# A change to a kernel

A Trainium2 kernel in Tile for eight cores. Each change is traced through the code before it is run; then its result is given, and at the end why.

## The inputs

From the reference program:

~~~python
kernel_name = 'mk_hybrid_d1_jaxref_r8_e00b52'
~~~

The reference program's inputs, by name, type and shape, before any split over the cores:

~~~text
L0_attn_a_x: bfloat16 [8, 512, 128]
L0_attn_a_w_qkv: bfloat16 [3072, 128]
L0_attn_a_w_fproj: bfloat16 [64, 32]
L0_attn_a_b_fproj: bfloat16 [64]
L0_attn_a_w_out: bfloat16 [128, 1024]
L0_attn_a_b_out: bfloat16 [128]
L0_attn_b_wq: bfloat16 [128, 128]
L0_attn_b_bq: bfloat16 [128]
L0_attn_b_wk: bfloat16 [128, 128]
L0_attn_b_bk: bfloat16 [128]
L0_attn_b_wv: bfloat16 [128, 128]
L0_attn_b_bv: bfloat16 [128]
L0_attn_b_wo: bfloat16 [128, 128]
L0_attn_b_bo: bfloat16 [128]
L0_ffn_w1: bfloat16 [512, 128]
L0_ffn_b1: bfloat16 [512]
L0_ffn_w2: bfloat16 [128, 512]
L0_ffn_b2: bfloat16 [128]
~~~

## The kernel

This version passes the check below. Parts that the changes do not touch are left out, as marked.

~~~python
import numpy as np
import ml_dtypes
from concourse import mybir
from concourse.libnrt import PhysicalAddress
from concourse.replica_groups import get_dma_mask_from_physical, logical_to_physical_core_id
BF = mybir.dt.bfloat16
F32 = mybir.dt.float32
ACT = mybir.ActivationFunctionType
ALU = mybir.AluOpType
AX = mybir.AxisListType
def input_shard_spec():
    return {"L0_attn_a_x": (("core_a", "core_b", "hbm"), None, None)}
C_ID, C_COS, C_SIN, C_FOUR, C_KM, C_VM, C_JM, C_M4, C_E0 = 0, 128, 640, 1152, 1664, 1728, 1856, 2112, 2116
C_VM2 = 2628
C_END = 2756
R_B1, R_BO, R_B2, R_BBO, R_BQ, R_BK, R_BV, R_END = 0, 512, 640, 768, 896, 1024, 1152, 1280
def _consts():
    c = np.zeros((128, C_END), np.float64)
    c[:, C_ID:C_ID + 128] = np.eye(128)
    freqs = (10000.0 ** (-np.arange(0, 64, 2, dtype=np.float32) / np.float32(64))).astype(np.float32)
    pos = np.arange(512).astype(np.float32)[:, None]
    ang = (pos * freqs).astype(np.float32)
# ... lines 23 to 38 left out
    for t in range(4):
        for h in range(16):
            for j in range(4):
                if j > t:
                    c[:, C_JM + t * 64 + h * 4 + j] = -1e30
    for h in range(16):
        for j in range(2):
            c[h * 2 + j, C_VM2 + h * 8:C_VM2 + h * 8 + 8] = 1.0
    c[0, C_E0:C_E0 + 512] = 1.0
    for p in range(128):
        c[p, C_M4 + (p // 8) % 4] = 1.0
    return c.astype(np.float32).astype(ml_dtypes.bfloat16)
def _routes(arm):
    first, node = arm.logical - arm.logical % 8, int(arm) // 128
    phys = [logical_to_physical_core_id(first + r, node) for r in range(8)]
    masks = {r: get_dma_mask_from_physical(phys[r], phys[0]) for r in range(1, 8)}
    return PhysicalAddress.from_phys(phys[0], node_id=node), masks
ORDER = """
gelu1 x10 bnu0 agu0 epu0 ceu0 pwu0 x11 b1 slu0 cb1 bnu1 wp tru0 ctu0 agu1 wp wp wp upf00 epu1 upf02 ceu1 pwu1 upf03
gef00 upf01 ds0 chA gef03 dn00 slu1 gef02 wo dn03 gef01 tru1 dn02 ctu1 wp dn01 upf11 upf12 x20 ds1 gef11 upf10 upf13
bnb0 gef12 dn11 gef13 agb0 wp dn12 gef10 epb0 wp dn13 ceb0 pwb0 exp wp dn10 x21 slb0 bnb1 wp wp wp wp trb0 m0 ctb0
agb1 cm0 wp wp q0 epb1 ceb1 pwb1 km0 v0 cq0 mk0 k0 ckm0 cv0 xm0 late ck0 kx0 wo vm0 slb1 is0 s01 vx0 mx0 si0 m1 trb1
mk1 ie0 s00 e01 ctb1 su0 q1 rc0 k1 cq1 e00 s11 cm1 ai0 xm1 mk3 km1 at0 vm1 mk2 e11 s10 ckm1 kx1 ck1 in0 cat0 e10 s31
vx1 ir0 is1 im0 v1 e31 mx1 s30 si1 cv1 bo0 in1 ie1 cbo0 e30 rb0 s21 ir1 su1 im1 x30 wp bo1 e21 rc1 s20 x3b0 cbo1 ai1
rb1 at1 e20 x31 in3 x3b1 bng0 fs0 ir3 cat1 im3 gelu2 agg0 in2 epg0 ceg0 pwg0 bo3 ir2 im2 cbo3 chB wp ws wp bo2 rb3
slg0 cbo2 cnt x33 ccnt ws wp rb2 x3b3 bng3 x32 agg3 wp wp trg0 x3b2 epg3 bad ceg3 pwg3 ctg0 bng2 wp wp wp upg01 agg2
upg03 epg2 upg00 slg3 geg01 pwg2 upg02 ceg2 trg3 geg03 ctg3 fd1 slg2 geg00 trg2 fd3 geg02 ctg2 fd0 fd2 yv ya
""".split()
ON_ACT = """cat1 cbo2 cbo3 ck0 ckm0 cm0 cq0 ctb0 ctg0 ctu0 cv0""".split()
def kernel(tc, ins, outs):
    nc = tc.nc
    out = outs[0]
    g = lambda n: ins["L0_" + n]
    PE, V, S, G = nc.tensor, nc.vector, nc.scalar, nc.gpsimd
    EN = mybir.EngineType
    ctab = nc.inline_tensor(_consts())
    with tc.sbuf_pool(name="w", bufs=1) as wp, tc.sbuf_pool(name="rot", bufs=3) as rp, \
            tc.sbuf_pool(name="pt", bufs=2) as ptp, tc.sbuf_pool(name="sm", bufs=4) as sp, \
            tc.psum_pool(name="ps", bufs=2) as pp:
        tiles = {}
        def T(shape, dt, name):
            if name not in tiles:
                tiles[name] = wp.tile(shape, dt, name=name)
            return tiles[name]
        table = [None, None]
        def load_table(name):
            if table[1] is None:
                table[0] = S.preload_act_table_set(name).ins
            else:
                with tc.issue_after(table[1]):
                    table[0] = S.preload_act_table_set(name).ins
        def act(*a, **k):
            if table[0] is None:
                table[1] = S.activation(*a, **k).ins
            else:
                with tc.issue_after(table[0]):
                    table[1] = S.activation(*a, **k).ins
        x = T([128, 4, 128], BF, "x")
        nc.sync.dma_start(out=x[:], in_=g("attn_a_x")[0].rearrange("(t p) e -> p t e", t=4))
        c = T([128, C_END], BF, "c")
        nc.scalar.dma_start(out=c[:, 0:128], in_=ctab[:, 0:128])
        wT = T([128, 3, 1024], BF, "wT")
        for i in range(3):
            nc.sync.dma_start_transpose(out=wT[:, i:i + 1], in_=g("attn_a_w_qkv")[1024 * i:1024 * i + 1024, :])
        wf = T([64, 32], BF, "wf")
        wfT = T([33, 2, 64], BF, "wfT")
# ... lines 105 to 109 left out
        load_table("natural_log_exp_and_others")
        nc.sync.dma_start(out=c[:, C_KM:C_END], in_=ctab[:, C_KM:C_END])
        woaT = T([128, 8, 128], BF, "woaT")
        wbT = T([128, 4, 128], BF, "wbT")
        w1 = T([128, 4, 128], BF, "w1")
        nc.sync.dma_start(out=w1[:], in_=g("ffn_w1").rearrange("(b p) e -> p b e", p=128))
        w2 = T([128, 512], BF, "w2")
        nc.sync.dma_start(out=w2[:], in_=g("ffn_w2")[:, :])
        for i, n in enumerate(("wq", "wk", "wv", "wo")):
            nc.sync.dma_start_transpose(out=wbT[:, i:i + 1], in_=g("attn_b_" + n)[:, :])
        nc.sync.dma_start_transpose(out=woaT[:], in_=g("attn_a_w_out")[:, :])
        zz = T([128, 512], BF, "zz")
        V.memset(zz[:], 0.0)
# ... lines 123 to 137 left out
        for n, o, w in (("ffn_b1", R_B1, 512), ("attn_a_b_out", R_BO, 128), ("ffn_b2", R_B2, 128), ("attn_b_bo", R_BBO, 128),
                        ("attn_b_bq", R_BQ, 128), ("attn_b_bk", R_BK, 128), ("attn_b_bv", R_BV, 128)):
            nc.sync.dma_start(out=rz[0:1, o:o + w], in_=g(n)[:].unsqueeze(0))
        e0 = c[:, C_E0:C_E0 + 512]
        ident = c[:, C_ID:C_ID + 128]
        cos, sin = c[:, C_COS:C_COS + 512], c[:, C_SIN:C_SIN + 512]
        def ps(tag, dt=F32):
            n = {"s": 2048, "p": 1024, "o": 1024}[tag] // (2 if dt == F32 else 1)
            return pp.tile([128, n], dt, name=tag, tag=tag)
        def stats(xt, cs):
            st = sp.tile([128, 4, 6], F32, name="st")
            for t in cs:
                V.bn_stats(out=st[:, t], in_=xt[:, t])
            return st
        def aggregate(st, cs):
            mv = sp.tile([128, 4, 2], F32, name="mv")
            for t in cs:
                V.bn_aggr(out=mv[:, t], in_=st[:, t])
            return mv
        def apply(xn, xt, mv, rs, cs):
            for t in cs:
                V.tensor_scalar(out=xn[:, t], in0=xt[:, t], scalar1=mv[:, t, 0:1], scalar2=rs[:, t:t + 1],
                                op0=ALU.subtract, op1=ALU.mult)
        def ln_stats(xt, cs):
            mv = aggregate(stats(xt, cs), cs)
            rs = sp.tile([128, 4], F32, name="rs")
            r2 = rs[:, cs[0]:cs[-1] + 1]
            V.tensor_scalar(out=r2, in0=mv[:, cs[0]:cs[-1] + 1, 1], scalar1=1e-5, scalar2=None, op0=ALU.add)
            G.tensor_tensor(out=r2, in0=r2, in1=half[:, 0:len(cs)], op=ALU.pow)
            return mv, rs
        def ln_center(xt, name, cs, mr):
            xc = T([128, 4, 128], BF, name + "c")
            for t in cs:
                V.tensor_scalar(out=xc[:, t], in0=xt[:, t], scalar1=mr[0][:, t, 0:1], scalar2=None, op0=ALU.subtract)
        def ln_scale(name, cs, mr):
            xc, xn = T([128, 4, 128], BF, name + "c"), T([128, 4, 128], BF, name + "n")
            for t in cs:
                V.tensor_scalar(out=xn[:, t], in0=xc[:, t], scalar1=mr[1][:, t:t + 1], scalar2=None, op0=ALU.mult)
        def ln_transpose(name, h, eng):
            xn, xT = T([128, 4, 128], BF, name + "n"), T([128, 512], BF, name + "T")
            pst = ps("o", BF)
            for i in range(2):
                PE.transpose(pst[:, i * 128:(i + 1) * 128], xn[:, 2 * h + i], ident)
            copy(eng, xT[:, 256 * h:256 * h + 256], pst[:, 0:256])
            return xT
        def copy(eng, o, i):
            if eng is S:
                S.copy(out=o, in_=i)
            else:
                eng.tensor_copy(out=o, in_=i)
# ... lines 188 to 190 left out
        xn1 = T([128, 4, 128], BF, "xn1")
        oa = T([128, 8, 4, 128], BF, "oa")
        rsum = T([128, 128], F32, "rsum")
        ri_all = rsum[:, 0:64].rearrange("p (h t e) -> p h t e", t=4, e=1)
        def warm(n, tag="s", cols=512):
            for i in range(n):
                pz = ps(tag)
                PE.matmul(pz[:, 0:cols], lhsT=zz[:, 0:128], rhs=zz[:, 0:cols], start=True, stop=True)
        def rotate_w(p, eng):
            f = slice(128 * p, 128 * p + 128)
            copy(eng, wR[:, :, f].rearrange("k j (h two i) -> k j h two i", h=2, two=2),
                 wT[:, 0:2, f].rearrange("k j (h i two) -> k j h two i", h=2, two=2)[:, :, :, ::-1, :])
        rope_t = {}
        both_cos = cos.unsqueeze(1).to_broadcast([128, 2, 512])
        both_sin = sin.unsqueeze(1).to_broadcast([128, 2, 512])
        def rope_tiles(p, names):
            d = rope_t.setdefault(p, {})
            for n in names:
                d[n] = rp.tile([128, 2, 512], BF, name=n)
            return d
        def rope_end(p, eng):
            d = rope_t[p]
            qk, t1, t2 = d["qk"], d["t1"], d["t2"]
            (G if p >= 3 else V).tensor_tensor(out=qk[:, 0], in0=t1[:, 0], in1=t2[:, 0], op=ALU.add)
            eng.tensor_tensor(out=qk[:, 1], in0=t1[:, 1], in1=t2[:, 1], op=ALU.add)
        def proj(p, j, tag="p"):
            d = rope_tiles(p, ("qk", "t1", "t2")) if j == 0 else rope_t[p]
            t1, t2 = d["t1"], d["t2"]
            w = (wT if j < 2 else wR)[:, j % 2, 128 * p:128 * p + 128]
            pq = ps(tag)
            PE.matmul(pq[:, 0:512], lhsT=w, rhs=xT[:], start=True, stop=True)
            if p == 0 and j >= 2:
                S.copy(out=t2[:, j % 2], in_=pq[:, 0:512])
                V.tensor_tensor(out=t2[:, j % 2], in0=t2[:, j % 2], in1=sin, op=ALU.mult)
            else:
                V.tensor_tensor(out=(t1 if j < 2 else t2)[:, j % 2], in0=pq[:, 0:512], in1=(cos if j < 2 else sin), op=ALU.mult)
            if j < 2 and not (p == 0 and j == 1):
                G.tensor_tensor(out=t1[:, j], in0=t1[:, j], in1=fT[:], op=ALU.add)
            if p == 0 and j == 2:
                V.tensor_tensor(out=t1[:, 1], in0=t1[:, 1], in1=fT[:], op=ALU.add)
            if j == 3:
                rope_end(p, V)
        queue = [nc.sync]
        def project(p, j):
            d = rope_tiles(p, ("qs", "rt")) if j == 0 else rope_t[p]
            pq = ps("p")
            PE.matmul(pq[:], lhsT=wT[:, j, 128 * p:128 * p + 128], rhs=xT[:], start=True, stop=True)
            V.tensor_copy(out=d["qs"][:, j], in_=pq[:])
            if j == 1:
                for h in range(2):
                    for two in range(2):
                        o = 64 * h + 32 * two
                        queue[0].dma_start(out=d["rt"][o:o + 32], in_=d["qs"][64 * h + 1 - two:64 * h + 64:2])
        def rope_cos(p):
            d = rope_tiles(p, ("t1",))
            V.tensor_tensor(out=d["t1"][:], in0=d["qs"][:], in1=both_cos, op=ALU.mult)
            G.dma_start(out=d["t1"][:], in_=fT[:].unsqueeze(1).to_broadcast([128, 2, 512]), accum_op=ALU.add)
        def rope_sin(p):
            d = rope_tiles(p, ("t2", "qk"))
            V.tensor_tensor(out=d["t2"][:], in0=d["rt"][:], in1=both_sin, op=ALU.mult)
            rope_end(p, G)
        pts, pos = {}, {}
        def scores(p, jt):
            if jt == 0:
                pts[p] = ptp.tile([128, 4, 2, 512], BF, name="pt")
            qk = rope_t[p]["qk"]
            pss = ps("s")
            for h in range(2):
                r = slice(h * 64, h * 64 + 64)
                PE.matmul(pss[:, h * 512:(h + 1) * 512], lhsT=qk[r, 1, jt * 128:(jt + 1) * 128],
                          rhs=qk[r, 0], start=True, stop=True)
            act(pts[p][:, jt].rearrange("p a b -> p (a b)"), pss[:], ACT.Exp, scale=0.125)
        scaling = []
        def attend_finish(hh):
            pov = pos[hh][:, 0:260].rearrange("p (i e) -> p i e", e=65)
            V.reciprocal(out=ri_all[:, hh], in_=pov[:, :, 64:65])
            scaling.append((hh, pov))
        def attend_scale():
            for hh, pov in scaling:
                V.tensor_tensor(out=oa[:, hh // 2, :, 64 * (hh % 2):64 * (hh % 2) + 64], in0=pov[:, :, 0:64],
                                in1=ri_all[:, hh].to_broadcast([128, 4, 64]), op=ALU.mult)
            del scaling[:]
        def attend(p, h, its):
            hh = 2 * p + h
            if its[0] == 0:
                pos[hh] = ps("o")
            po = pos[hh]
            for it in its:
                for jt in range(4):
                    PE.matmul(po[:, it * 65:it * 65 + 65], lhsT=pts[p][:, jt, h, it * 128:(it + 1) * 128],
                              rhs=va[:, jt, hh], start=jt == 0, stop=jt == 3)
            if its[-1] == 3:
                attend_finish(hh)
        def attend_by_key(p, jt):
            for h in range(2):
                hh = 2 * p + h
                if jt == 0:
                    pos[hh] = ps("o")
                for it in range(4):
                    PE.matmul(pos[hh][:, it * 65:it * 65 + 65], lhsT=pts[p][:, jt, h, it * 128:(it + 1) * 128],
                              rhs=va[:, jt, hh], start=jt == 0 and it == 0, stop=jt == 3, skip_group_check=True)
                if jt == 3:
                    attend_finish(hh)
        al1 = T([128, 4], F32, "al1")
        al2 = T([128, 1], F32, "al2")
        s1 = T([128, 512], BF, "s1")
        s2 = T([128, 512], BF, "s2")
        sa, sb = T([128, 512], BF, "sa"), T([128, 512], BF, "sb")
        w1T = T([128, 512], BF, "w1T")
        w2T = T([128, 512], BF, "w2T")
        m4x = T([128, 4, 128], BF, "m4x")
        perm = T([128, 4, 96], BF, "perm")
        def late_mask():
            G.memset(perm[:].rearrange("p a b -> p (a b)"), 0.0)
            G.tensor_copy(out=perm[:, :, 32:64], in_=ident.rearrange("p (q s) -> p s q", s=4))
            G.tensor_copy(out=m4x[:], in_=c[:, C_M4:C_M4 + 4].unsqueeze(2).to_broadcast([128, 4, 128]))
        def late_w1():
            w1f = w1[:].rearrange("p a b -> p (a b)")
            V.tensor_reduce(out=al1[:], in_=w1[:], axis=AX.X, op=ALU.add, apply_absolute_value=True)
            V.tensor_scalar(out=al1[:], in0=al1[:], scalar1=1.0 / 128, scalar2=None, op0=ALU.mult)
            V.tensor_scalar(out=sa[:], in0=w1f, scalar1=0.0, scalar2=None, op0=ALU.is_gt)
            V.tensor_scalar(out=sb[:], in0=w1f, scalar1=0.0, scalar2=None, op0=ALU.is_lt)
            G.tensor_tensor(out=s1[:], in0=sa[:], in1=sb[:], op=ALU.subtract)
        def scale_w1():
            for b in range(4):
                V.tensor_scalar(out=s1[:, b * 128:(b + 1) * 128], in0=s1[:, b * 128:(b + 1) * 128],
                                scalar1=al1[:, b:b + 1], scalar2=None, op0=ALU.mult)
        def transpose_w1():
            nc.sync.dma_start_transpose(out=w1T[:].rearrange("p (a b) -> p a b", b=128), in_=s1[:])
        def transpose_w2():
            nc.sync.dma_start_transpose(out=w2T[:].rearrange("p (a b) -> p a b", b=128), in_=s2[:])
        def late_w2():
            V.tensor_reduce(out=al2[:], in_=w2[:], axis=AX.X, op=ALU.add, apply_absolute_value=True)
            V.tensor_scalar(out=al2[:], in0=al2[:], scalar1=1.0 / 512, scalar2=None, op0=ALU.mult)
            V.tensor_scalar(out=sa[:], in0=w2[:], scalar1=0.0, scalar2=al2[:], op0=ALU.is_gt, op1=ALU.mult)
            V.tensor_scalar(out=sb[:], in0=w2[:], scalar1=0.0, scalar2=al2[:], op0=ALU.is_lt, op1=ALU.mult)
            G.tensor_tensor(out=s2[:], in0=sa[:], in1=sb[:], op=ALU.subtract)
        oT = T([128, 8, 4, 128], BF, "oT")
        def o_transposes(ps_, tag="p"):
            pw_ = ps(tag, BF)
            for i, p in enumerate(ps_):
                for t in range(4):
                    k = i * 4 + t
                    PE.transpose(pw_[:, k * 128:(k + 1) * 128], oa[:, p, t], ident)
            V.tensor_copy(out=oT[:, ps_[0]:ps_[0] + len(ps_)].rearrange("p a t b -> p (a t b)"), in_=pw_[:, 0:512 * len(ps_)])
        def o_transposed(p):
            nc.sync.dma_start_transpose(out=oT[:, p], in_=oa[:, p].rearrange("p t f -> p (t f)"))
        yacc = []
        def out_start():
            del yacc[:]
            for h in range(2):
                yacc.append(ps("p"))
                for i in range(2):
                    PE.matmul(yacc[h][:, i * 128:(i + 1) * 128], lhsT=e0[:, 0:128], rhs=rz[:, R_BO:R_BO + 128],
                              start=i == 0, stop=False, skip_group_check=True)
        def out_proj(p, ts=(0, 1, 2, 3)):
            for t in ts:
                PE.matmul(yacc[t // 2][:, (t % 2) * 128:(t % 2) * 128 + 128], lhsT=oT[:, p, t], rhs=woaT[:, p],
                          start=False, stop=p == 7, skip_group_check=True)
        def vproj(t):
            pv = ps("s")
            for n in range(2):
                PE.matmul(pv[:, n * 512:(n + 1) * 512], lhsT=xT[:, t * 128:(t + 1) * 128],
                          rhs=wT[:, 2, 512 * n:512 * n + 512], start=True, stop=True)
            S.copy(out=va[:, t, :, 0:64], in_=pv[:].rearrange("p (h d) -> p h d", d=64))
        fill = {
            0: [lambda: vproj(2), lambda: rotate_w(2, G)],
            1: [lambda: vproj(3)],
            9: [lambda: o_transposed(0)],
            13: [lambda: o_transposed(1)],
            17: [lambda: o_transposed(2)],
            18: [out_start],
            20: [lambda: out_proj(0)],
            21: [lambda: o_transposed(3), lambda: out_proj(1)],
            22: [lambda: out_proj(2), late_mask],
            23: [late_w1],
            25: [lambda: o_transposed(4), scale_w1, lambda: out_proj(3)],
            26: [transpose_w1, late_w2],
            27: [lambda: G.memset(every[:].rearrange("p h r e -> p (h r e)").bitcast(F32), 0.0)],
            28: [lambda: out_proj(4)],
            29: [lambda: o_transposed(5), transpose_w2],
            30: [lambda: o_transposed(6)],
        }
        for i in range(2):
            fill[i].insert(0, lambda j=i: proj(1, 2 + j))
        for i in range(4):
            fill.setdefault(2 + i, []).insert(0, lambda j=i: proj(2, j))
        for p in range(3, 8):
            for step, f in ((4 * p - 12, lambda p=p: project(p, 0)), (4 * p - 11, lambda p=p: project(p, 1)),
                            (4 * p - 10, lambda p=p: rope_cos(p)), (4 * p - 6, lambda p=p: rope_sin(p))):
                fill.setdefault(step, []).insert(0, f)
        ALL = {EN.PE, EN.DVE, EN.Activation, EN.Pool}
        with tc.manual_schedule(engines=ALL | {EN.SP}):
            warm(6)
            mv = aggregate(stats(x, range(4)), range(4))
            lv = sp.tile([128, 4], F32, name="lv")
            rs = sp.tile([128, 4], F32, name="rs")
# ... lines 388 to 393 left out
            rotate_w(0, S)
            warm(3)
            pst = ps("o", BF)
            for t in range(4):
# ... lines 398 to 402 left out
            rotate_w(1, G)
            proj(0, 0)
            proj(0, 1)
            proj(0, 2, "s")
            proj(0, 3, "s")
            vproj(0)
            proj(1, 0)
            vproj(1)
            proj(1, 1)
            for i in range(32):
                p, j = i // 4, i % 4
                scores(p, j)
                if 1 <= p < 7:
                    attend(p - 1, j // 2, ((0, 1), (2, 3))[j % 2])
                elif p == 7 and j < 2:
                    attend(6, j, (0, 1, 2, 3))
                elif p == 7:
                    attend_by_key(7, j - 2)
                for k, f in enumerate(fill.get(i, ())):
                    f()
                    if k == 0:
                        attend_scale()
                attend_scale()
            attend_by_key(7, 2)
            out_proj(5)
            attend_by_key(7, 3)
            out_proj(6)
            for h in range(2):
                ts = slice(2 * h, 2 * h + 2)
                for hh, pov in scaling:
                    V.tensor_tensor(out=oa[:, 7, ts, 64 * (hh % 2):64 * (hh % 2) + 64], in0=pov[:, ts, 0:64],
                                    in1=ri_all[:, hh, ts].to_broadcast([128, 2, 64]), op=ALU.mult)
            del scaling[:]
            for h in range(2):
                pw_ = ps("s", BF)
                for i in range(2):
                    PE.transpose(pw_[:, i * 128:(i + 1) * 128], oa[:, 7, 2 * h + i], ident)
                S.copy(out=oT[:, 7, 2 * h:2 * h + 2].rearrange("p t b -> p (t b)"), in_=pw_[:, 0:256])
            for h in range(2):
                out_proj(7, (2 * h, 2 * h + 1))
        b1c = T([128, 4], F32, "b1c")
        x1 = T([128, 4, 128], F32, "x1")
        x2 = T([128, 4, 128], F32, "x2")
        x3 = T([128, 4, 128], F32, "x3")
        x3b = T([128, 4, 128], BF, "x3b")
        y = T([64, 2, 512], BF, "y")
        hT = T([128, 4, 512], BF, "hT")
        def half_of(a, h):
            return a[:, 2 * h:2 * h + 2].rearrange("p t e -> p (t e)")
        def residual_a(h):
            V.tensor_tensor(out=half_of(x1, h), in0=yacc[h][:, 0:256], in1=half_of(x, h), op=ALU.add)
        def bias_columns():
            pb = ps("p")
            for b in range(4):
                PE.matmul(pb[:, b:b + 1], lhsT=rz[:, R_B1 + b * 128:R_B1 + (b + 1) * 128], rhs=e0[:, 0:1], start=True, stop=True)
            V.tensor_copy(out=b1c[:], in_=pb[:, 0:4])
        def ffn_up(nT, h, bs):
            cols = slice(256 * h, 256 * h + 256)
            for b in bs:
                ph = ps("s" if b % 2 else "p")
                PE.matmul(ph[:, 0:256], lhsT=w1T[:, b * 128:(b + 1) * 128], rhs=nT[:, cols], start=True, stop=True)
                act(hT[:, b, cols], ph[:, 0:256], ACT.Gelu_apprx_tanh, bias=b1c[:, b:b + 1])
        def down_start():
            py = ps("o")
            for i in range(2):
                PE.matmul(py[:, i * 128:(i + 1) * 128], lhsT=e0[:, 0:128], rhs=rz[:, R_B2:R_B2 + 128], start=i == 0, stop=False, skip_group_check=True)
            return py
        def down(py, h, b):
            for i in range(2):
                t = 2 * h + i
                PE.matmul(py[:, i * 128:(i + 1) * 128], lhsT=hT[:, b, t * 128:(t + 1) * 128], rhs=w2T[:, b * 128:(b + 1) * 128],
                          start=False, stop=b == 3, skip_group_check=True)
        def down_end(py, h):
            V.tensor_tensor(out=half_of(x2, h), in0=py[:, 0:256], in1=half_of(x1, h), op=ALU.add)
        def final_start(h):
            py = ps("o")
            for st in range(4):
                o = py[0:64, st * 128:(st + 1) * 128]
                PE.matmul(o, lhsT=e0[:, 0:64], rhs=rz[:, R_B2:R_B2 + 128], start=st == 0, stop=False, skip_group_check=True)
                for i in range(2):
                    PE.matmul(o, lhsT=perm[:, st, 32 - 32 * i:96 - 32 * i], rhs=x3b[:, 2 * h + i], start=False, stop=False, skip_group_check=True)
            return py
        def final(nT, h):
            ffn_up(nT, h, (0, 1, 2, 3))
            py = final_start(h)
            for b in range(4):
                final_down(py, h, b)
            V.tensor_copy(out=y[:, h, 0:256], in_=py[0:64, 0:256])
            S.copy(out=y[:, h, 256:512], in_=py[0:64, 256:512])
        def final_down(py, h, b):
            for st in range(4):
                PE.matmul(py[0:64, st * 128:(st + 1) * 128], lhsT=hT[:, b, 256 * h + st:256 * h + 256:4], rhs=w2T[:, b * 128:(b + 1) * 128],
                          start=False, stop=b == 3, skip_group_check=True)
        SC = 1.0 / float(np.sqrt(8.0))
# ... lines 497 to 500 left out
        def biased(o, lhsT, rhs, lb, rb):
            PE.matmul(o, lhsT=lhsT, rhs=rhs, start=True, stop=False)
            PE.matmul(o, lhsT=lb, rhs=rb, start=False, stop=True)
        def scores_b(ch, gg):
            cs = slice(ch * 128, (ch + 1) * 128)
            pss = ps("s")
            for i in range(2):
                r = slice(32 * (gg * 2 + i), 32 * (gg * 2 + i) + 32)
                PE.matmul(pss[:, i * 512:(i + 1) * 512], lhsT=kT[r, cs], rhs=qx[r, :, cs], start=True, stop=True)
            act(pbs[:, ch, gg * 8:gg * 8 + 8].rearrange("p h t -> p (h t)"), pss[:], ACT.Exp, scale=SC)
        def exact_scores_b(ch, gg):
# ... lines 512 to 516 left out
            ms = sp.tile([128, 8, 1], F32, name="ms")
            psv = pss[:].rearrange("p (h s) -> p h s", s=128)
            V.tensor_reduce(out=ms[:, :, 0], in_=psv, axis=AX.X, op=ALU.max)
            sf = sp.tile([128, 8, 128], F32, name="sf")
            V.tensor_tensor(out=sf[:], in0=psv, in1=ms[:].to_broadcast([128, 8, 128]), op=ALU.subtract)
            pe = sp.tile([128, 8, 128], BF, name="pe")
            act(pe[:], sf[:], ACT.Exp, scale=SC)
# ... lines 524 to 528 left out
        okb = T([128, 128], BF, "okb")
        cnt = T([1, 1], F32, "cnt")
        bad = T([1, 1], mybir.dt.int32, "bad")
        def check(cs):
            V.tensor_scalar(out=okc[:, cs], in0=rsum[:, cs], scalar1=1e-20, scalar2=1e20, op0=ALU.max, op1=ALU.min)
            V.tensor_tensor(out=okb[:, cs], in0=okc[:, cs], in1=rsum[:, cs], op=ALU.is_equal)
        xmb = T([128, 4], BF, "xmb")
# ... lines 536 to 540 left out
        def q_b(bT, h):
            cols = slice(256 * h, 256 * h + 256)
            pq = ps("p")
            biased(pq[:, 0:256], wbT[:, 0], bT[:, cols], rz[:, R_BQ:R_BQ + 128], e0[:, 0:256])
            return pq
        def k_b(bT, h, eng):
            cols = slice(256 * h, 256 * h + 256)
            pk = ps("p")
            biased(pk[:, 0:256], wbT[:, 1], bT[:, cols], rz[:, R_BK:R_BK + 128], e0[:, 0:256])
            copy(eng, kT[:, cols], pk[:, 0:256])
        def mask_q(ch, src):
            V.tensor_tensor(out=qx[:, :, 128 * ch:128 * ch + 128], in0=src.unsqueeze(1).to_broadcast([128, 4, 128]), in1=m4x[:], op=ALU.mult)
        def means_b(h):
            bn = T([128, 4, 128], BF, "bn")
            pv = ps("o")
            for i in range(2):
                PE.matmul(pv[:, i:1 + i], lhsT=bn[:, 2 * h + i], rhs=mean1[:], start=True, stop=True)
            V.tensor_copy(out=xmb[:, 2 * h:2 * h + 2], in_=pv[:, 0:2])
        def values_b(bT, h):
            pv = ps("o")
            for i in range(2):
                t = 2 * h + i
                biased(pv[:, i * 128:(i + 1) * 128], bT[:, t * 128:(t + 1) * 128], wbT[:, 2], e0[:, 0:128], rz[:, R_BV:R_BV + 128])
            V.tensor_copy(out=vb[:, 2 * h:2 * h + 2, :, 0:8], in_=pv[:, 0:256].rearrange("p (t h d) -> p t h d", h=16, d=8))
        def inter_means(h):
            d, J = inter[h], 2 * h + 2
            pm = ps("o")
            biased(pm[:, 0:J], wbT[:, 1], xmb[:, 0:J], rz[:, R_BK:R_BK + 128], e0[:, 0:J])
            G.tensor_copy(out=d["xm16"][:], in_=xmb[:, 0:J].unsqueeze(1).to_broadcast([128, 16, J]))
            V.tensor_copy(out=d["km"][:], in_=pm[:, 0:J])
            V.tensor_tensor(out=d["kmx"][:], in0=c[:, C_KM:C_KM + 64].rearrange("p (h j) -> p h j", j=4)[:, :, 0:J],
                            in1=d["km"][:].unsqueeze(1).to_broadcast([128, 16, J]), op=ALU.mult)
        def inter_scores(h):
            d, J = inter[h], 2 * h + 2
            pi = ps("p")
            for i in range(2):
                t = 2 * h + i
                o = pi[:, i * 16 * J:(i + 1) * 16 * J]
                mask = c[:, C_JM + 64 * t:C_JM + 64 * t + 64].rearrange("p (h j) -> p h j", j=4)[:, :, 0:J]
                biased(o, qT[:, t * 128:(t + 1) * 128], d["kmx"][:].rearrange("p h j -> p (h j)"), e0[:, 0:128], mask)
            psi = pi[:, 0:32 * J].rearrange("p (a j) -> p a j", j=J)
            V.tensor_reduce(out=d["mx"][:, :, 0], in_=psi, axis=AX.X, op=ALU.max)
            V.tensor_tensor(out=d["si"][:], in0=psi, in1=d["mx"][:].to_broadcast([128, 32, J]), op=ALU.subtract)
        def inter_values(h):
            d, J = inter[h], 2 * h + 2
            pm2 = ps("o")
            biased(pm2[0:16 * J, 0:128], d["xm16"][:].rearrange("p h j -> p (h j)"), wbT[:, 2], e0[:, 0:16 * J], rz[:, R_BV:R_BV + 128])
            cm = C_VM if h else C_VM2
            V.tensor_tensor(out=d["vmx"][:], in0=pm2[0:16 * J, 0:128], in1=c[0:16 * J, cm:cm + 128], op=ALU.mult)
        def inter_exp(h):
            sif = inter[h]["si"][:].rearrange("p a j -> p (a j)")
            act(sif, sif, ACT.Exp, scale=SC)
        def inter_weights(h):
            d, J = inter[h], 2 * h + 2
            V.tensor_reduce(out=d["su"][:, :, 0], in_=d["si"][:], axis=AX.X, op=ALU.add)
            V.reciprocal(out=d["su"][:], in_=d["su"][:])
            V.tensor_tensor(out=d["ai"][:].rearrange("p t (h j) -> p (t h) j", j=J), in0=d["si"][:],
                            in1=d["su"][:].to_broadcast([128, 32, J]), op=ALU.mult)
        def inter_transpose(h, eng):
            d, J = inter[h], 2 * h + 2
            pa = ps("p", BF)
            for i in range(2):
                PE.transpose(pa[0:16 * J, i * 128:(i + 1) * 128], d["ai"][:, i], ident)
            copy(eng, d["aT"][:], pa[0:16 * J, 0:256])
        def intra(t):
            po = ps("o")
            for h in range(16):
                PE.matmul(po[:, h * 9:h * 9 + 9], lhsT=pbs[:, t, h], rhs=vb[:, t, h], start=True, stop=True)
            pov = po[:, 0:144].rearrange("p (h e) -> p h e", e=9)
            rb = rsum[:, 64 + 16 * t:80 + 16 * t].unsqueeze(2)
            V.reciprocal(out=rb, in_=pov[:, :, 8:9])
            V.tensor_tensor(out=ob[:, t], in0=pov[:, :, 0:8], in1=rb.to_broadcast([128, 16, 8]), op=ALU.mult)
        obT = T([128, 4, 128], BF, "obT")
        def both(t, eng):
            pt_ = ps("p")
            PE.matmul(pt_[:, 0:128], lhsT=ob[:, t].rearrange("p h d -> p (h d)"), rhs=ident, start=True, stop=False)
            d = inter[t // 2]
            PE.matmul(pt_[:, 0:128], lhsT=d["vmx"][:], rhs=d["aT"][:, (t % 2) * 128:(t % 2) * 128 + 128], start=False, stop=True)
            copy(eng, obT[:, t], pt_[:, 0:128])
        def residual_b(t):
            py = ps("o")
            biased(py[:, 0:128], obT[:, t], wbT[:, 3], e0[:, 0:128], rz[:, R_BBO:R_BBO + 128])
            V.tensor_tensor(out=x3[:, t], in0=py[:, 0:128], in1=x2[:, t], op=ALU.add)
            G.tensor_copy(out=x3b[:, t], in_=x3[:, t])
        def middle(exact):
            tasks = {}
            tl = {}
            def add(name, eng, dur, deps, fn, alloc=None, frees=()):
                tasks[name] = fn
            def cp(name, dep, n, out, in_, two=False):
                on_act = name in ON_ACT
                dur = 51 + 0.833 * n if on_act else 65 + (0.52 if two else 1.04) * n
                add(name, "ACT" if on_act else "DVE", dur, [dep], lambda: copy(S if on_act else V, out, in_()), frees=[dep])
            sc = exact_scores_b if exact else None
            def ln(n, xt, cs, deps, tag):
                k = n + tag
                st, mv, rs = sp.tile([128, 4, 6], F32, name="st"), sp.tile([128, 4, 2], F32, name="mv"), sp.tile([128, 4], F32, name="rs")
# ... lines 638 to 640 left out
                def bn():
                    for t in cs:
                        V.bn_stats(out=st[:, t], in_=xt[:, t])
                def ag():
                    for t in cs:
                        V.bn_aggr(out=mv[:, t], in_=st[:, t])
                def ce():
                    for t in cs:
                        V.tensor_scalar(out=xc[:, t], in0=xt[:, t], scalar1=mv[:, t, 0:1], scalar2=None, op0=ALU.subtract)
                def sl():
                    for t in cs:
                        V.tensor_scalar(out=xn[:, t], in0=xc[:, t], scalar1=rs[:, t:t + 1], scalar2=None, op0=ALU.mult)
                def tr():
                    tl[k] = ps("o", BF)
                    for i, t in enumerate(cs):
                        PE.transpose(tl[k][:, i * 128:(i + 1) * 128], xn[:, t], ident)
# ... lines 657 to 666 left out
            def ups(w, nT, h, deps, gelu_dep):
                cols = slice(256 * h, 256 * h + 256)
                for b in range(4):
                    k, tag = "%s%d%d" % (w, h, b), "sp"[b % 2]
                    def up(b=b, k=k, tag=tag):
                        tl[k] = ps(tag)
                        PE.matmul(tl[k][:, 0:256], lhsT=w1T[:, b * 128:(b + 1) * 128], rhs=nT[:, cols], start=True, stop=True)
                    add("up" + k, "PE", 213, deps, up, alloc=tag)
                    add("ge" + k, "ACT", 358, ["up" + k] + gelu_dep, lambda b=b, k=k: act(
                        hT[:, b, cols], tl[k][:, 0:256], ACT.Gelu_apprx_tanh, bias=b1c[:, b:b + 1]), frees=["up" + k])
# ... lines 677 to 680 left out
            def b1_start():
                tl["b1"] = ps("p")
                for b in range(4):
                    PE.matmul(tl["b1"][:, b:b + 1], lhsT=rz[:, R_B1 + b * 128:R_B1 + (b + 1) * 128], rhs=e0[:, 0:1], start=True, stop=True)
# ... lines 685 to 689 left out
                def ds(h=h):
                    tl["d%d" % h] = down_start()
# ... lines 692 to 698 left out
            for h in range(2):
                hs = str(h)
                bt = ln("b", x2, (2 * h, 2 * h + 1), ["x2" + hs], hs)
                def kp(h=h):
                    tl["k%d" % h] = ps("p")
                    biased(tl["k%d" % h][:, 0:256], wbT[:, 1], bT[:, 256 * h:256 * h + 256], rz[:, R_BK:R_BK + 128], e0[:, 0:256])
                def qp(h=h):
                    tl["q%d" % h] = ps("p")
                    biased(tl["q%d" % h][:, 0:256], wbT[:, 0], bT[:, 256 * h:256 * h + 256], rz[:, R_BQ:R_BQ + 128], e0[:, 0:256])
                def vp(h=h):
                    tl["v%d" % h] = ps("o")
                    for i in range(2):
                        t = 2 * h + i
                        biased(tl["v%d" % h][:, i * 128:(i + 1) * 128], bT[:, t * 128:(t + 1) * 128], wbT[:, 2], e0[:, 0:128], rz[:, R_BV:R_BV + 128])
                def mp(h=h):
                    tl["m%d" % h] = ps("o")
                    for i in range(2):
                        PE.matmul(tl["m%d" % h][:, i:1 + i], lhsT=T([128, 4, 128], BF, "bn")[:, 2 * h + i], rhs=mean1[:], start=True, stop=True)
# ... lines 717 to 729 left out
                for t in (2 * h, 2 * h + 1):
                    for gg in range(2):
# ... lines 732 to 735 left out
                        def sb_(t=t, gg=gg, k=k):
                            tl["s" + k] = ps("s")
                            cs = slice(t * 128, (t + 1) * 128)
                            for i in range(2):
                                r = slice(32 * (gg * 2 + i), 32 * (gg * 2 + i) + 32)
                                PE.matmul(tl["s" + k][:, i * 512:(i + 1) * 512], lhsT=kT[r, cs], rhs=qx[r, :, cs], start=True, stop=True)
                        add("s" + k, "PE", 430, ["ck" + hs, "mk%d" % t], sb_, alloc="s")
                        add("e" + k, "ACT", 904, ["s" + k, "exp"], lambda t=t, gg=gg, k=k: act(
                            pbs[:, t, gg * 8:gg * 8 + 8].rearrange("p h t -> p (h t)"), tl["s" + k][:], ACT.Exp, scale=SC), frees=["s" + k])
            if not exact:
                add("late", "Pool", 30, ["pwb1"], lambda: G.memset(every[:, 1, 7, 511:512], 0.0))
            for h in range(2):
                d, J, hs, ms = inter[h], 2 * h + 2, str(h), ["cm%d" % i for i in range(h + 1)]
                w = 132 + 70 * h
                def kmp(h=h, J=J):
                    tl["km%d" % h] = ps("o")
                    biased(tl["km%d" % h][:, 0:J], wbT[:, 1], xmb[:, 0:J], rz[:, R_BK:R_BK + 128], e0[:, 0:J])
                def isc(h=h, J=J, d=d):
                    tl["is%d" % h] = ps("p")
                    for i in range(2):
                        t = 2 * h + i
                        mask = c[:, C_JM + 64 * t:C_JM + 64 * t + 64].rearrange("p (h j) -> p h j", j=4)[:, :, 0:J]
                        biased(tl["is%d" % h][:, i * 16 * J:(i + 1) * 16 * J], qT[:, t * 128:(t + 1) * 128], d["kmx"][:].rearrange("p h j -> p (h j)"), e0[:, 0:128], mask)
                def psi(h=h, J=J):
                    return tl["is%d" % h][:, 0:32 * J].rearrange("p (a j) -> p a j", j=J)
                def vmp(h=h, J=J, d=d):
                    tl["vm%d" % h] = ps("o")
                    biased(tl["vm%d" % h][0:16 * J, 0:128], d["xm16"][:].rearrange("p h j -> p (h j)"), wbT[:, 2], e0[:, 0:16 * J], rz[:, R_BV:R_BV + 128])
                def atp(h=h, J=J, d=d):
                    tl["at%d" % h] = ps("p", BF)
                    for i in range(2):
                        PE.transpose(tl["at%d" % h][0:16 * J, i * 128:(i + 1) * 128], d["ai"][:, i], ident)
# ... lines 768 to 776 left out
                add("si" + hs, "DVE", w, ["mx" + hs], lambda d=d, psi=psi, J=J: V.tensor_tensor(
                    out=d["si"][:], in0=psi(), in1=d["mx"][:].to_broadcast([128, 32, J]), op=ALU.subtract), frees=["is" + hs])
                add("ie" + hs, "ACT", 150 + 50 * h, ["si" + hs, "exp"], lambda h=h: inter_exp(h))
                add("su" + hs, "DVE", w, ["ie" + hs], lambda d=d: V.tensor_reduce(out=d["su"][:, :, 0], in_=d["si"][:], axis=AX.X, op=ALU.add))
                add("rc" + hs, "DVE", 269, ["su" + hs], lambda d=d: V.reciprocal(out=d["su"][:], in_=d["su"][:]))
# ... lines 782 to 786 left out
                add("vx" + hs, "DVE", 202, ["vm" + hs], lambda d=d, J=J, h=h, cmask=cmask: V.tensor_tensor(
                    out=d["vmx"][:], in0=tl["vm%d" % h][0:16 * J, 0:128], in1=c[0:16 * J, cmask:cmask + 128], op=ALU.mult), frees=["vm" + hs])
            add("gelu2", "ACT", 1283, ["e%d%d" % (t, gg) for t in range(4) for gg in range(2)] + ["ie0", "ie1"],
                lambda: load_table("gelu_apprx_tanh_and_others"))
            for t in range(4):
                ts, h = str(t), t // 2
                rb = rsum[:, 64 + 16 * t:80 + 16 * t].unsqueeze(2)
                def pov(t=t):
                    return tl["in%d" % t][:, 0:144].rearrange("p (h e) -> p h e", e=9)
                def inp(t=t):
                    tl["in%d" % t] = ps("o")
                    for hd in range(16):
                        PE.matmul(tl["in%d" % t][:, hd * 9:hd * 9 + 9], lhsT=pbs[:, t, hd], rhs=vb[:, t, hd], start=True, stop=True)
                def bop(t=t, d=inter[h]):
                    tl["bo%d" % t] = ps("p")
                    o = tl["bo%d" % t][:, 0:128]
                    PE.matmul(o, lhsT=ob[:, t].rearrange("p h d -> p (h d)"), rhs=ident, start=True, stop=False)
                    PE.matmul(o, lhsT=d["vmx"][:], rhs=d["aT"][:, (t % 2) * 128:(t % 2) * 128 + 128], start=False, stop=True)
                def rbp(t=t):
                    tl["rb%d" % t] = ps("o")
                    biased(tl["rb%d" % t][:, 0:128], obT[:, t], wbT[:, 3], e0[:, 0:128], rz[:, R_BBO:R_BBO + 128])
# ... lines 808 to 815 left out
                add("x3b" + ts, "Pool", 230, ["x3" + ts], lambda t=t: G.tensor_copy(out=x3b[:, t], in_=x3[:, t]))
            add("chB", "DVE", 364, ["ir%d" % t for t in range(4)], lambda: check(slice(64, 128)))
            def cntp():
                tl["cnt"] = ps("p")
                PE.matmul(tl["cnt"][0:1, 0:128], lhsT=ones[:], rhs=okb[:], start=True, stop=True)
            add("cnt", "PE", 107, ["chA", "chB"], cntp, alloc="p")
            add("ccnt", "DVE", 198, ["cnt"], lambda: V.tensor_reduce(out=cnt[:], in_=tl["cnt"][0:1, 0:128], axis=AX.X, op=ALU.add), frees=["cnt"])
            add("bad", "DVE", 69, ["ccnt"], lambda: V.tensor_scalar(out=bad[:], in0=cnt[:], scalar1=float(128 * 128), scalar2=None, op0=ALU.is_lt))
            gT = T([128, 512], BF, "gT")
            g0 = ln("g", x3, (0, 1), ["x30", "x31"], "0")
            g1 = [ln("g", x3, (t,), ["x3%d" % t], str(t)) for t in (2, 3)]
            def fs(h):
                tl["y%d" % h] = final_start(h)
            add("fs0", "PE", 1200, ["x3b0", "x3b1"], lambda: fs(0), alloc="o")
            ups("g", gT, 0, [g0], ["gelu2"])
            for b in range(4):
                add("fd%d" % b, "PE", 428, ["geg0%d" % b, "fs0"], lambda b=b: final_down(tl["y0"], 0, b))
            add("yv", "DVE", 331, ["fd%d" % b for b in range(4)], lambda: V.tensor_copy(out=y[:, 0, 0:256], in_=tl["y0"][0:64, 0:256]), frees=["fs0"])
            add("ya", "ACT", 264, ["fd%d" % b for b in range(4)], lambda: S.copy(out=y[:, 0, 256:512], in_=tl["y0"][0:64, 256:512]), frees=["fs0"])
            for n in list(tasks) if exact else ORDER:
                if n in tasks:
                    tasks[n]()
                else:
                    warm(1, n[1], 256)
            return gT
        with tc.manual_schedule(engines=ALL):
            nT = middle(False)
        flag = nc.values_load(bad[0:1, 0:1], engines=(EN.PE, EN.DVE, EN.Activation, EN.Pool, EN.SP), min_val=0, max_val=1)
        def send(cc, h):
            for arm in tc.SwitchCoreId([EN.Pool], n=128):
                rank = arm.logical % 8
                to, masks = _routes(arm)
                if rank:
                    cc.remote_dma(every[:, h, rank], y[:, h], remote_sem=cc.sems[h],
                                  pid=to.pnc, routing_id=to.rid, dma_engine_mask=masks[rank])
                else:
# ... lines 852 to 856 left out
        with tc.collective(replica_groups=[list(range(8))], shared_outs=[every[:]], sems=2) as cc:
            table[0] = table[1] = None
            with tc.If(flag < 1, preferred_fallthrough_block=True) as fast:
                send(cc, 0)
                final(nT, 1)
            table[0] = table[1] = None
            with fast.Else():
                table[1] = None
                load_table("natural_log_exp_and_others")
                queue[0] = S
                for p in range(8):
                    if p < 3:
# ... lines 869 to 875 left out
                    pts[p] = ptp.tile([128, 4, 2, 512], BF, name="pt")
                    qk = rope_t[p]["qk"]
                    for h in range(2):
                        r = slice(h * 64, h * 64 + 64)
                        for it in range(4):
                            pss = ps("s")
                            PE.matmul(pss[:, 0:512], lhsT=qk[r, 0, it * 128:(it + 1) * 128], rhs=qk[r, 1], start=True, stop=True)
                            ms = sp.tile([128, 1], F32, name="ma")
                            V.tensor_reduce(out=ms[:], in_=pss[:, 0:512], axis=AX.X, op=ALU.max)
                            V.tensor_scalar(out=ms[:], in0=ms[:], scalar1=-0.125, scalar2=None, op0=ALU.mult)
                            pe = sp.tile([128, 4, 128], BF, name="pa")
                            act(pe[:].rearrange("p a b -> p (a b)"), pss[:, 0:512], ACT.Exp, scale=0.125, bias=ms[:])
# ... lines 888 to 892 left out
                        attend(p, h, (0, 1, 2, 3))
                    attend_scale()
                    o_transposes([p])
                out_start()
                for p in range(8):
                    out_proj(p)
                nT = middle(True)
                send(cc, 0)
                final(nT, 1)
            table[0] = table[1] = None
            send(cc, 1)
            for h in range(2):
                nc.sync.dma_start(out=out[1:8, 256 * h:256 * h + 256].rearrange("r (q s) e -> q r (s e)", s=4), in_=every[:, h, 1:8])
            nc.scalar.dma_start(out=out[0].rearrange("(h q s) e -> q h (s e)", h=2, s=4), in_=y[:])
~~~

## The check

Each version is built for the chip and then run in the instruction-level simulator with its race detector on. The run must end, and the outputs must be finite and agree with the reference within bounds. A version can fail by a data race, a semaphore race, a deadlock, NaN or inf, wrong values, a read of memory that it has not written, or a refusal by the build. The simulator fills memory that was never written with NaN and refuses most reads of bytes that still belong to an earlier tile. Tile gives a tile its slot at its first write; tiles of one tag take their slots in the order in which the code first writes them, while other ready work may be reordered; a deadlock over slots is found when the kernel is built. The race detector takes semaphore waits and drains, with what follows from them, as order. Queue order serves between TensorE's matmuls and transposes, except in the row-tile case below; on another engine it does not order a compute instruction's write after an earlier compute instruction's read, whatever the distance. It also counts as data races, when nothing orders them, two engines on one PSUM bank and 32-partition quadrant, reads included; two matmuls from different row tiles of one tiling mode into one bank and quadrant; and two Pool instructions in which different Q7 cores both read or both write the same 16 partitions, the cores being counted from each operand's start partition. A wait on an engine's compute instruction covers its earlier compute instructions. Most reads of SBUF or PSUM bytes last written under another tensor's name are refused, padding included.

## Change 1, to the kernel above

~~~diff
--- before.py
+++ after.py
@@ -54,15 +54,16 @@
     masks = {r: get_dma_mask_from_physical(phys[r], phys[0]) for r in range(1, 8)}
     return PhysicalAddress.from_phys(phys[0], node_id=node), masks
 ORDER = """
-gelu1 x10 bnu0 agu0 epu0 ceu0 pwu0 x11 b1 slu0 cb1 bnu1 wp tru0 ctu0 agu1 wp wp wp upf00 epu1 upf02 ceu1 pwu1 upf03
-gef00 upf01 ds0 chA gef03 dn00 slu1 gef02 wo dn03 gef01 tru1 dn02 ctu1 wp dn01 upf11 upf12 x20 ds1 gef11 upf10 upf13
-bnb0 gef12 dn11 gef13 agb0 wp dn12 gef10 epb0 wp dn13 ceb0 pwb0 exp wp dn10 x21 slb0 bnb1 wp wp wp wp trb0 m0 ctb0
-agb1 cm0 wp wp q0 epb1 ceb1 pwb1 km0 v0 cq0 mk0 k0 ckm0 cv0 xm0 late ck0 kx0 wo vm0 slb1 is0 s01 vx0 mx0 si0 m1 trb1
-mk1 ie0 s00 e01 ctb1 su0 q1 rc0 k1 cq1 e00 s11 cm1 ai0 xm1 mk3 km1 at0 vm1 mk2 e11 s10 ckm1 kx1 ck1 in0 cat0 e10 s31
-vx1 ir0 is1 im0 v1 e31 mx1 s30 si1 cv1 bo0 in1 ie1 cbo0 e30 rb0 s21 ir1 su1 im1 x30 wp bo1 e21 rc1 s20 x3b0 cbo1 ai1
-rb1 at1 e20 x31 in3 x3b1 bng0 fs0 ir3 cat1 im3 gelu2 agg0 in2 epg0 ceg0 pwg0 bo3 ir2 im2 cbo3 chB wp ws wp bo2 rb3
-slg0 cbo2 cnt x33 ccnt ws wp rb2 x3b3 bng3 x32 agg3 wp wp trg0 x3b2 epg3 bad ceg3 pwg3 ctg0 bng2 wp wp wp upg01 agg2
-upg03 epg2 upg00 slg3 geg01 pwg2 upg02 ceg2 trg3 geg03 ctg3 fd1 slg2 geg00 trg2 fd3 geg02 ctg2 fd0 fd2 yv ya
+gelu1 x10 bnu0 agu0 epu0 ceu0 pwu0 x11 b1 slu0 bnu1 wp wo wo wp tru0 ctu0 cb1 agu1 wp wo ws wp wo ws wp upf02 epu1
+ceu1 upf03 pwu1 upf01 gef02 upf00 chA ds0 gef03 wo dn02 slu1 gef01 wo ws dn03 tru1 gef00 dn01 ctu1 wp wp upf11 dn00
+upf12 gef11 upf13 x20 upf10 ds1 gef12 dn11 bnb0 gef13 wp wo dn12 gef10 agb0 wp wo dn13 exp epb0 ceb0 pwb0 wp wp dn10
+x21 slb0 bnb1 wp wp wo wp wp wo wp wp wo wp wp wo m0 trb0 cm0 ctb0 agb1 wp wp ws km0 xm0 ckm0 epb1 wp wp ws q0 pwb1
+kx0 ceb1 k0 cq0 v0 mk0 ck0 late vm0 cv0 is0 slb1 s01 mk1 trb1 mx0 s11 e01 ctb1 si0 vx0 q1 k1 ie0 cq1 s00 e11 su0 v1
+rc0 m1 mk2 e00 wp s10 cv1 cm1 ai0 km1 xm1 ck1 at0 e10 vm1 ckm1 s20 kx1 vx1 mk3 is1 in0 e20 mx1 s31 si1 cat0 ir0 in1
+ie1 e31 im0 s30 su1 ir1 bo0 im1 e30 wp wo bo1 cbo0 s21 rc1 cbo1 rb0 ai1 rb1 e21 x30 at1 x31 wp in3 x3b0 x3b1 bng0 cat1
+ir3 wp wo in2 gelu2 agg0 im3 ceg0 wp wp bo3 fs0 ir2 im2 cbo3 chB bo2 rb3 epg0 cbo2 cnt pwg0 x33 ccnt ws ws wp ws rb2
+bng3 x3b3 x32 slg0 x3b2 bng2 wp wp ws wp wp ws wp wp wo trg0 agg3 bad ctg0 epg3 agg2 pwg3 epg2 ceg3 wp wp ws wp wp ws
+wp upg03 ceg2 upg02 pwg2 upg00 geg03 slg3 upg01 trg3 geg02 ctg3 fd3 slg2 geg00 trg2 fd2 geg01 ctg2 fd0 fd1 yv ya
 """.split()
 ON_ACT = """cat1 cbo2 cbo3 ck0 ckm0 cm0 cq0 ctb0 ctg0 ctu0 cv0""".split()
 def kernel(tc, ins, outs):
@@ -240,7 +241,8 @@
                 for h in range(2):
                     for two in range(2):
                         o = 64 * h + 32 * two
-                        queue[0].dma_start(out=d["rt"][o:o + 32], in_=d["qs"][64 * h + 1 - two:64 * h + 64:2])
+                        queue[0].dma_start(out=d["rt"][o:o + 32].rearrange("p j t -> p (j t)"),
+                                           in_=d["qs"][64 * h + 1 - two:64 * h + 64:2].rearrange("p j t -> p (j t)"))
         def rope_cos(p):
             d = rope_tiles(p, ("t1",))
             V.tensor_tensor(out=d["t1"][:], in0=d["qs"][:], in1=both_cos, op=ALU.mult)
@@ -310,7 +312,7 @@
             V.tensor_scalar(out=al1[:], in0=al1[:], scalar1=1.0 / 128, scalar2=None, op0=ALU.mult)
             V.tensor_scalar(out=sa[:], in0=w1f, scalar1=0.0, scalar2=None, op0=ALU.is_gt)
             V.tensor_scalar(out=sb[:], in0=w1f, scalar1=0.0, scalar2=None, op0=ALU.is_lt)
-            G.tensor_tensor(out=s1[:], in0=sa[:], in1=sb[:], op=ALU.subtract)
+            V.tensor_tensor(out=s1[:], in0=sa[:], in1=sb[:], op=ALU.subtract)
         def scale_w1():
             for b in range(4):
                 V.tensor_scalar(out=s1[:, b * 128:(b + 1) * 128], in0=s1[:, b * 128:(b + 1) * 128],
@@ -324,7 +326,7 @@
             V.tensor_scalar(out=al2[:], in0=al2[:], scalar1=1.0 / 512, scalar2=None, op0=ALU.mult)
             V.tensor_scalar(out=sa[:], in0=w2[:], scalar1=0.0, scalar2=al2[:], op0=ALU.is_gt, op1=ALU.mult)
             V.tensor_scalar(out=sb[:], in0=w2[:], scalar1=0.0, scalar2=al2[:], op0=ALU.is_lt, op1=ALU.mult)
-            G.tensor_tensor(out=s2[:], in0=sa[:], in1=sb[:], op=ALU.subtract)
+            V.tensor_tensor(out=s2[:], in0=sa[:], in1=sb[:], op=ALU.subtract)
         oT = T([128, 8, 4, 128], BF, "oT")
         def o_transposes(ps_, tag="p"):
             pw_ = ps(tag, BF)
@@ -333,8 +335,8 @@
                     k = i * 4 + t
                     PE.transpose(pw_[:, k * 128:(k + 1) * 128], oa[:, p, t], ident)
             V.tensor_copy(out=oT[:, ps_[0]:ps_[0] + len(ps_)].rearrange("p a t b -> p (a t b)"), in_=pw_[:, 0:512 * len(ps_)])
-        def o_transposed(p):
-            nc.sync.dma_start_transpose(out=oT[:, p], in_=oa[:, p].rearrange("p t f -> p (t f)"))
+        def o_transposed(p, n=2):
+            nc.sync.dma_start_transpose(out=oT[:, p:p + n].rearrange("p k t f -> p (k t) f"), in_=oa[:, p:p + n].rearrange("p k t f -> p (k t f)"))
         yacc = []
         def out_start():
             del yacc[:]
@@ -356,20 +358,19 @@
         fill = {
             0: [lambda: vproj(2), lambda: rotate_w(2, G)],
             1: [lambda: vproj(3)],
-            9: [lambda: o_transposed(0)],
-            13: [lambda: o_transposed(1)],
-            17: [lambda: o_transposed(2)],
+            13: [lambda: o_transposed(0)],
             18: [out_start],
-            20: [lambda: out_proj(0)],
-            21: [lambda: o_transposed(3), lambda: out_proj(1)],
-            22: [lambda: out_proj(2), late_mask],
+            19: [lambda: out_proj(0)],
+            20: [lambda: out_proj(1)],
+            21: [lambda: o_transposed(2)],
+            22: [late_mask],
             23: [late_w1],
-            25: [lambda: o_transposed(4), scale_w1, lambda: out_proj(3)],
-            26: [transpose_w1, late_w2],
+            24: [scale_w1, transpose_w1],
+            25: [lambda: out_proj(2), late_w2],
+            26: [transpose_w2, lambda: out_proj(3)],
             27: [lambda: G.memset(every[:].rearrange("p h r e -> p (h r e)").bitcast(F32), 0.0)],
-            28: [lambda: out_proj(4)],
-            29: [lambda: o_transposed(5), transpose_w2],
-            30: [lambda: o_transposed(6)],
+            28: [lambda: o_transposed(4)],
+            30: [lambda: o_transposed(6, 1)],
         }
         for i in range(2):
             fill[i].insert(0, lambda j=i: proj(1, 2 + j))
@@ -412,32 +413,36 @@
             for i in range(32):
                 p, j = i // 4, i % 4
                 scores(p, j)
+                todo = list(fill.get(i, ()))
+                if todo:
+                    todo.pop(0)()
+                attend_scale()
                 if 1 <= p < 7:
                     attend(p - 1, j // 2, ((0, 1), (2, 3))[j % 2])
                 elif p == 7 and j < 2:
                     attend(6, j, (0, 1, 2, 3))
                 elif p == 7:
+                    attend_scale()
                     attend_by_key(7, j - 2)
-                for k, f in enumerate(fill.get(i, ())):
+                for f in todo:
                     f()
-                    if k == 0:
-                        attend_scale()
-                attend_scale()
             attend_by_key(7, 2)
+            out_proj(4)
             out_proj(5)
             attend_by_key(7, 3)
-            out_proj(6)
             for h in range(2):
                 ts = slice(2 * h, 2 * h + 2)
                 for hh, pov in scaling:
                     V.tensor_tensor(out=oa[:, 7, ts, 64 * (hh % 2):64 * (hh % 2) + 64], in0=pov[:, ts, 0:64],
                                     in1=ri_all[:, hh, ts].to_broadcast([128, 2, 64]), op=ALU.mult)
+            warm(4, "s", 256)
             del scaling[:]
             for h in range(2):
                 pw_ = ps("s", BF)
                 for i in range(2):
                     PE.transpose(pw_[:, i * 128:(i + 1) * 128], oa[:, 7, 2 * h + i], ident)
                 S.copy(out=oT[:, 7, 2 * h:2 * h + 2].rearrange("p t b -> p (t b)"), in_=pw_[:, 0:256])
+            out_proj(6)
             for h in range(2):
                 out_proj(7, (2 * h, 2 * h + 1))
         b1c = T([128, 4], F32, "b1c")
@@ -836,7 +841,7 @@
                 if n in tasks:
                     tasks[n]()
                 else:
-                    warm(1, n[1], 256)
+                    warm(1, n[1], 128)
             return gT
         with tc.manual_schedule(engines=ALL):
             nT = middle(False)
~~~

### Trace

1. The diff, in order.
   - ORDER: a new sequence for the tasks of `middle(False)`. It touches PSUM tags "s", "p" and "o".
   - `project`: the `rt` DMAs use flattened views.
   - `late_w1`, `late_w2`: the subtractions into `s1`, `s2` move from Pool to Vector.
   - `o_transposed`: it takes `n=2` pairs per DMA, reads `oa[:, p:p+n]` and writes `oT[:, p:p+n]`.
   - `fill`: new steps for transposes, projections and weight work.
   - Main loop: the first fill item runs, then `attend_scale()`, then attend, then the other fill items. The trailing `attend_scale()` is gone.
   - Tail: `out_proj(4)` is added, `out_proj(6)` moves, and `warm(4, "s", 256)` is added.
   - Warm matmuls in `middle` go from 256 to 128 columns.

2. ORDER. Does an early task hold a slot too long? After `b1` ("p") come `wp`, `wo`, `wo`, `wp`, and only after `tru0 ctu0` comes `cb1`. The tag has two slots: b1 holds one and the warm tiles can use the other. Even if a warm tile needs b1's slot, `cb1` on Vector needs only b1's matmuls. Vector's earlier work is `slu0` and `bnu1`, which wait on no warm matmul. No cycle appears there. Producers such as `x10`, `x11`, `m0`, `cm0`, `km0` and `is0` keep their relative order. The task bodies in the left-out lines cannot be settled here.

3. `project`. `d["rt"][o:o+32]` is [32, 2, 512] and its flat view is [32, 1024]. The source `64h+1-two : 64h+64 : 2` has 32 partitions for two=1 (start 0) and 32 for two=0 (start 1). Both sides flatten (j t) alike, and dim 0 still carries the partitions. The same bytes move.

4. Vector subtractions. `sa`, `sb` and `s1` are bf16 [128, 512] in SBUF, starting at partition 0. Vector accepts a two-input subtract, and both inputs start in one quadrant. `s1` is written at step 23, scaled at 24 and transposed at 24 after the scale. `s2` is written at 25 by `late_w2` and transposed at 26. `sa` and `sb` are rewritten at 25 after the read at 23, and Tile tracks the dependence. These orders hold.

5. `o_transposed` shapes. For n=2 the input is [128, 1024] and the output [128, 8, 128], that is (k t)=8 blocks of 128. `oa[:, p, t]` block order matches `oT[:, p, t]`. The element type is 2 bytes, there are 128 partitions, the destination is SBUF, and the issuer is SP: all as the Trainium skill's page on DMA bandwidth and descriptors requires. With n=1 it equals the former call.

6. Fill lists with their inserts. For p=3..7 the inserts fall at steps 0,1,2,6 / 4,5,6,10 / 8,9,10,14 / 12,13,14,18 / 16,17,18,22, and `proj(2, j)` at 2..5. So `fill[13] = [project(6,1), o_transposed(0)]`, `fill[18] = [rope_cos(7), rope_sin(6), out_start]`, `fill[21] = [o_transposed(2)]`, `fill[28] = [o_transposed(4)]` and `fill[30] = [o_transposed(6,1)]`. The last three lists have one item each.

7. When is `oa` written? `attend_finish(hh)` does not write `oa` but appends to `scaling`; `oa` is written by `attend_scale()`. Pair q is attended at steps 4(q+1)..4(q+1)+3, with head 2q finishing at j=1 and head 2q+1 at j=3. Attend now stands after the step's `attend_scale()`, so a head that finishes at step i is scaled at step i+1, after that step's first fill item.
   - Pair 0: head 1 finishes at 7 and is scaled at 8. Pair 1: head 3 finishes at 11 and is scaled at 12. The transpose at 13 sees both.
   - Pair 3: head 7 finishes at 19 and is scaled at 20. The transpose at 21 sees it although it is popped first.

8. Does step 28 see pair 5 whole? Pair 5 is attended at 24..27. Step 27 runs `scores(6,3)`, pops the `every` memset, calls `attend_scale()`, then `attend(5, 1, (2,3))`, which puts hh=11 into `scaling`. No todo item remains and nothing scales afterwards. Step 28 runs `scores(7,0)`, then `todo.pop(0)()`, which is `o_transposed(4)` reading `oa[:, 4:6]`. Only then does `attend_scale()` write `oa[:, 5, :, 64:128]` for hh=11.

   The read therefore stands before the only write of those bytes. Tile makes the later write wait for the read; it cannot turn the two round.

9. Could an earlier writer cover these bytes? `oa` is a `bufs=1` tile of its own, made by `T([128, 8, 4, 128], BF, "oa")`. The printed code writes it only in `attend_scale` and in the pair-7 tail. Head 11 is scaled once on this path. No memset of `oa` is printed. The columns 64:128 of pair 5, 4×64 per partition, have no printed writer before the DMA.

10. Step 30 likewise. `attend(6, 1, ...)` at step 29 finishes hh=13 after that step's scale. Step 30 pops `o_transposed(6, 1)`, reading `oa[:, 6]`, before `attend_scale()` writes `oa[:, 6, :, 64:128]`. The same fault, for head 13.

11. Is the stale `oT` consumed? `out_proj(5)` after the loop and `out_proj(6)` after the tail transposes use `oT[:, 5]` and `oT[:, 6]` as lhsT. The NaN from unwritten memory would enter `yacc`, then `x1`. The overflow check looks at `rsum`, which comes from the reciprocals and stays good, so no detour to the exact path is forced by this.

12. Remaining places.
    - PSUM "o": hh's tile needs hh-2's scaled. At i=4p the scale precedes attend, so this is fine. At step 30 two scales precede `attend_by_key(7,0)`, which takes two slots: fine.
    - PSUM "p": the last `project` is at 17 and `out_start` at 18 takes both slots, so no other "p" user appears before the residual.
    - `out_proj(0)` at 19 follows `out_start`. `out_proj(2)` at 25 and `out_proj(3)` at 26 follow the transpose at 21.
    - Tail: every pair 0..7 is projected once, with pair 7 last and carrying stop. `warm(4, "s", 256)` takes "s" slots whose readers precede it.
    - 128-column warms stay within `zz` and a bank.

13. Weighing. The read at step 28 is certain on every schedule, since program order itself puts it before the write; step 30 repeats it. It is met before any consequence in the output. The bytes are never-written SBUF, so the first fault is the unwritten read, with NaN as its visible effect downstream; which of the two the simulator reports first is the one doubt. The forecast is a failure by reading unwritten memory.

Verdict before the run: it reads memory that it has not written, or goes out of bounds (chance of passing: 4 in 100).

### Result

The version read memory that it had not written, or went out of bounds.

~~~text
concourse.bass_interp.WorkerFailure: Worker process crashed during simulation: 1 (exit code 1), 2 (exit code 1), 3 (exit code 1), 4 (exit code 1), 5 (exit code 1), 6 (exit code 1), 7 (exit code 1), 8 (exit code 1)
Worker 1 raised RuntimeError: Attempt to read data for sbuf tensor oa_166 (id: 28) accessed memory that's partially uninitialized
(The other workers' errors are in this exception's `raised`, and on stderr.)
~~~

## Trying a fix

Steps 8 and 10 of the trace found this fault. The message's partially uninitialized `oa_166` (id 28) is `oa`, and the likely read is `o_transposed(4)` at fill step 28, before head 11 is scaled. `o_transposed(6, 1)` at step 30 repeats it with head 13.

~~~diff
--- before.py
+++ after.py
@@ -370,6 +370,6 @@
             26: [transpose_w2, lambda: out_proj(3)],
             27: [lambda: G.memset(every[:].rearrange("p h r e -> p (h r e)").bitcast(F32), 0.0)],
-            28: [lambda: o_transposed(4)],
-            30: [lambda: o_transposed(6, 1)],
+            28: [attend_scale, lambda: o_transposed(4)],
+            30: [attend_scale, lambda: o_transposed(6, 1)],
         }
         for i in range(2):
~~~

With `attend_scale` as first item, steps 28 and 30 scale heads 11 and 13 before the transposes, which now run after the attend. The loop's own scale then finds an empty list. The "o" slots are freed as early as before, and no tile is added. Steps 13 and 21 already see whole pairs. What remains is a fault that the crash hid in the new `ORDER` or the tail, whose left-out task bodies cannot be checked. Chance of passing: 88 in 100.

The patched version passed the check.

The run confirms the patched order; the patched version was not run on a chip. The patch cures the fault: both transposes now follow the last scaling of the pairs they read. It gives up no part of the change, only the two transposes' place ahead of the step's scale and attend. Calling `attend_scale()` before `todo.pop(0)()` in the loop would also serve, but would touch every step. Neither hunk line was tested alone.

## Why change 1 failed

The deciding rule comes from the message and the stated check: a DMA's read of never-written SBUF bytes is refused. Tile keeps program order between a read and a later write, so no schedule repairs it. The former loop also ran its first fill item before `attend_scale()`, but a trailing `attend_scale()` closed each step, and the transposes of pairs 5 and 6 stood at steps 29 and 30. A chip would be harmed too: stale bytes reach `oT`.

The trace in hindsight. The forecast was right, and step 8 decided it, with step 10 for the repeat. Two statements need correction. Step 7 has every pair q attended over steps 4(q+1)..4(q+1)+3, which holds for pairs 0 to 5 only: pair 6 is attended at steps 28 and 29, as step 10 uses, and pair 7 from step 30 on. Step 11 says that `rsum` stays good, which holds only for its first 64 columns. NaN in `x1` would go on through `middle(False)` to the reciprocals in columns 64:128, where `is_equal` would fail, so a detour to the exact path could well follow.

The result settles the doubt in step 13: the read itself is refused before any NaN reaches an output. The patched version shows that the new `ORDER`, the flattened DMAs and the paired transposes pass the check together. Step 2 rested partly on left-out task bodies.

To carry over. When a loop's deferred write, here `attend_scale()`, moves relative to the list of queued actions, check that every queued action that reads the data comes after that write. The step right after the last `attend_finish` of the data is the place most easily missed, since an action there may still run ahead of the write.
